# A change to a kernel

A Trainium2 kernel in Tile for eight cores. Each change is traced through the code before it is run; then its result is given, and at the end why.

## The inputs

The reference program's inputs, by name, type and shape, before any split over the cores:

~~~text
x: bfloat16 [64, 256, 256]
adj: bfloat16 [64, 256, 256]
L0_gnn_W_ioux: bfloat16 [512, 256]
L0_gnn_b_ioux: bfloat16 [512]
L0_gnn_W_iouh: bfloat16 [512, 256]
L0_gnn_b_iouh: bfloat16 [512]
L0_gnn_W_coux: bfloat16 [256, 256]
L0_gnn_b_coux: bfloat16 [256]
L0_gnn_W_couh: bfloat16 [256, 256]
L0_gnn_b_couh: bfloat16 [256]
L1_gnn_W: bfloat16 [256, 256]
L1_gnn_b: bfloat16 [256]
L2_gnn_Wv: bfloat16 [256, 256]
L2_gnn_bv: bfloat16 [256]
L2_gnn_Wk: bfloat16 [256, 256]
L2_gnn_bk: bfloat16 [256]
L2_gnn_Wq: bfloat16 [256, 256]
L2_gnn_bq: bfloat16 [256]
L2_gnn_Wo: bfloat16 [256, 256]
L2_gnn_bo: bfloat16 [256]
L3_gnn_Wq: bfloat16 [256, 256]
L3_gnn_bq: bfloat16 [256]
L3_gnn_Wk: bfloat16 [256, 256]
L3_gnn_bk: bfloat16 [256]
L3_gnn_Wv: bfloat16 [256, 256]
L3_gnn_bv: bfloat16 [256]
L3_gnn_Wo: bfloat16 [256, 256]
L3_gnn_bo: bfloat16 [256]
~~~

## The kernel

This version passes the check below. Lines that stand in the diff are not repeated here, as marked.

~~~python
# ... lines 1 to 4 stand in the diff
BF = mybir.dt.bfloat16
ALU = mybir.AluOpType
ACT = mybir.ActivationFunctionType
# ... lines 8 to 53 stand in the diff
                        pattern=[[-1, 128]], channel_multiplier=1)
        ones = cp.tile([128, 128], BF, name="ones")
        V.memset(ones[:], 1.0)
        warm = cp.tile([128, 1], BF, name="warm")
        S.activation(warm[:], ones[:, 0:1], ACT.Tanh)
        mhalf = cp.tile([128, 2], F32, name="mhalf")
        V.memset(mhalf[:], -0.5)
        e0 = cp.tile([128, 128], BF, name="e0")
# ... lines 62 to 74 stand in the diff
        for nm, ko in (("L0_gnn_W_coux", 2), ("L0_gnn_W_ioux", 4), ("L0_gnn_W_iouh", 4), ("L0_gnn_W_couh", 2),
                       ("L1_gnn_W", 2)):
            wnat[nm] = cp.tile([128, ko, 256], BF, name="n_" + nm)
        bt = cp.tile([128, 12], BF, name="bt")
        def ldb(b, ea, ex):
            ld(ea, ADJ[b][:], ins["adj"][b].rearrange("(c p) f -> p c f", p=128))
            ld(ex, X[b][:], ins["x"][b].rearrange("(c p) f -> p c f", p=128))
        ldb(0, nc.sync, nc.scalar)
        ldb(1, nc.sync, nc.scalar)
        ldw(nc.scalar, wnat["L0_gnn_W_coux"][:], "L0_gnn_W_coux")
        ldb(2, nc.sync, nc.sync)
        ldw(nc.scalar, wnat["L0_gnn_W_ioux"][:], "L0_gnn_W_ioux")
        ldb(3, nc.sync, nc.sync)
        for nm in ("L0_gnn_W_iouh", "L0_gnn_W_couh"):
            ldw(nc.scalar, wnat[nm][:], nm)
        for k, (nm, n) in enumerate((("L0_gnn_b_ioux", 4), ("L0_gnn_b_iouh", 4), ("L0_gnn_b_coux", 2),
                                     ("L0_gnn_b_couh", 2))):
            off = (0, 4, 8, 10)[k]
            ld(nc.scalar, bt[:, off:off + n], ins[nm].rearrange("(c p) -> p c", p=128))
        for b in range(4, 8):
            ldb(b, nc.sync, nc.sync)
        ldw(nc.sync, wnat["L1_gnn_W"][:], "L1_gnn_W")
        W = {}
        for nm in ("L2_gnn_Wv", "L2_gnn_Wk", "L2_gnn_Wq", "L2_gnn_Wo", "L3_gnn_Wv", "L3_gnn_Wk", "L3_gnn_Wq",
                   "L3_gnn_Wo"):
            W[nm] = cp.tile([128, 2, 256], BF, name="w_" + nm)
            ldw(nc.sync, W[nm][:], nm)
        b2 = cp.tile([128, 10], BF, name="b2")
        for k, nm in enumerate(("L2_gnn_bq", "L2_gnn_bk", "L3_gnn_bq", "L3_gnn_bk", "L3_gnn_bv")):
            ld(nc.sync, b2[:, 2 * k:2 * k + 2], ins[nm].rearrange("(c p) -> p c", p=128))
        for k, nm in enumerate(("L1_gnn_b", "L2_gnn_bv", "L2_gnn_bo", "L3_gnn_bo")):
            ld(nc.sync, brow[0:1, k, :], ins[nm].rearrange("(o f) -> o f", o=1))
        bg = cp.tile([128, 4], F32, name="bg")
        bc = cp.tile([128, 2], F32, name="bc")
        b2f = cp.tile([128, 10], F32, name="b2f")
        WT = {}
        for nm, src in wnat.items():
            WT[nm] = cp.tile([128, 2, src.shape[1] * 128], BF, name="t_" + nm)
        wgx, wgh = WT["L0_gnn_W_ioux"], WT["L0_gnn_W_iouh"]
        wcx, wch = WT["L0_gnn_W_coux"], WT["L0_gnn_W_couh"]
        w1 = WT["L1_gnn_W"]
        def wtrans(nm):
            src = wnat[nm]
            ko = src.shape[1]
            for k in range(2):
                p = ps([128, ko * 128], BF)
# ... lines 121 to 132 stand in the diff
        HT = [pp.tile([128, 2, 4, 128], BF, name=f"ht{g}") for g in range(2)]
        A0, LD, ADJTS, M01, RS, DIS, DCOL = [], [], [], [], [], [], []
        for b in range(8):
            A0.append(pp.tile([128, 2, 256], BF, name=f"a0{b}"))
            LD.append(pp.tile([128, 2, 128], BF, name=f"ld{b}"))
            ADJTS.append(pp.tile([128, 2, 256], BF, name=f"adjts{b}"))
            M01.append(pp.tile([128, 2, 256], BF, name=f"m01{b}"))
            RS.append(pp.tile([128, 256], BF, name=f"rs{b}"))
            DIS.append(pp.tile([128, 2], F32, name=f"dis{b}"))
        for k in range(2):
            DCOL.append(pp.tile([128, 2, 128], BF, name=f"dcol{k}"))
# ... lines 144 to 149 stand in the diff
            p = ps([128, 2, 256], BF)
            for j in range(2):
                for i in range(2):
# ... lines 153 to 159 stand in the diff
                    T.matmul(pd[:, i:i + 1], adjt[:, j, i * 128:(i + 1) * 128], ones[:, 0:1], start=(j == 0),
                             stop=(j == 1))
            dg = wp.tile([128, 2], F32, name="dg", bufs=4)
            V.tensor_scalar(dg[:], pd[:], 1e-30, None, ALU.max)
            nz = wp.tile([128, 2], F32, name="nz", bufs=4)
            V.tensor_scalar(nz[:], pd[:], 0.0, None, ALU.not_equal)
# ... lines 166 to 175 stand in the diff
                    T.transpose(p[:, d, c * 128:(c + 1) * 128], X[b][:, c, d * 128:(d + 1) * 128], ident[:])
            V.tensor_copy(XT[g][:, :, bi, :], p[:])
            pa = ps([128, 2, 256])
            for j in range(2):
                for i in range(2):
# ... lines 181 to 188 stand in the diff
                                pattern=[[-1, 128]], channel_multiplier=1)
            for c in range(2):
                blk = a0[:, c, c * 128:(c + 1) * 128]
                G.affine_select(out=ldt[:, c, :], in_=blk, compare_op=ALU.is_gt, fill=0.0, base=0,
                                pattern=[[1, 128]], channel_multiplier=-1)
            pu = ps([128, 2, 256])
            for c in range(2):
                for k in range(2):
                    T.matmul(pu[:, c, :], XT[g][:, k, bi, c * 128:(c + 1) * 128], wcx[:, k, :], start=(k == 0),
# ... lines 198 to 204 stand in the diff
                T.matmul(px[:, d, 0:128], X[b][:, 0, dd], udt[:, 0, :], start=True, stop=False)
                T.matmul(px[:, d, 0:128], X[b][:, 1, dd], a0[:, 1, 0:128], start=False, stop=True)
                T.matmul(px[:, d, 128:256], X[b][:, 1, dd], udt[:, 1, :], start=True, stop=True)
            S.copy(XP0[g][:, :, bi, :], px[:])
            pn = ps([128, 2, 256])
            T.matmul(pn[:, 0, :], udt[:, 0, :], X[b][:, 0, :], start=True, stop=False)
# ... lines 211 to 230 stand in the diff
                c, hf = divmod(t, 2)
                o64 = 64 * hf
                blk = slice(64 * t, 64 * t + 64)
                def gate_x(p, o0, wx):
                    for o in range(2):
                        oo = slice((o0 + o) * 128, (o0 + o + 1) * 128)
                        for k in range(2):
                            T.matmul(p[:, o, :], wx[:, k, oo], XT[g][:, k, :, blk], start=(o == 0 and k == 0),
                                     stop=False, skip_group_check=True)
                def gate_h(p, o0, wh, rhs, bias, scale):
                    s = lt((128, 2, 4, 64))
                    for o in range(2):
                        oo = slice((o0 + o) * 128, (o0 + o + 1) * 128)
                        for k in range(2):
                            T.matmul(p[:, o, :], wh[:, k, oo], rhs[:, k, :, :], start=False, stop=(k == 1),
                                     skip_group_check=True)
                        S.activation(s[:, o].rearrange("p b n -> p (b n)"), p[:, o, :], ACT.Tanh,
# ... lines 248 to 253 stand in the diff
                        b = 4 * g + bi
                        if c == 1:
                            T.matmul(xp[:, d, bi, :], H[g][:, bi, 0, dd], A0[b][:, 0, 128 + o64:128 + o64 + 64],
# ... lines 257 to 292 stand in the diff
        NVA = 4
        VA = [pp.tile([128, 2, 8, 33], BF, name=f"va{k}") for k in range(NVA)]
        for k in range(NVA):
            G.memset(VA[k][:], 1.0)
        def tail_consts():
            V.tensor_copy(b2f[:], b2[:])
            V.tensor_copy(b2v[:, :, 0:1], b2[:, 8:10].unsqueeze(2))
            pb = ps([128, 256])
            for k in range(2):
# ... lines 302 to 308 stand in the diff
            for c in range(2):
                V.bn_stats(st[:, c, :], y[:, c, :])
            for c in range(2):
                V.bn_aggr(mv[:, c, :], st[:, c, :])
# ... lines 313 to 319 stand in the diff
            return o
        def transpose_x(x):
            p = ps([128, 2, 256], BF)
            for d in range(2):
                for c in range(2):
                    T.transpose(p[:, d, c * 128:(c + 1) * 128], x[:, c, d * 128:(d + 1) * 128], ident[:])
            o = tt()
            V.tensor_copy(o[:], p[:])
            return o
        def tail(b):
# ... lines 330 to 338 stand in the diff
                    T.matmul(p[:, d, :], x1[:, j, d * 128:(d + 1) * 128], ADJTS[b][:, j, :], start=(j == 0),
# ... lines 340 to 364 stand in the diff
                for o in range(2):
                    for k in range(2):
                        T.matmul(p[:, o, :], W[w][:, k, o * 128:(o + 1) * 128], xt[:, k, :], start=(k == 0),
                                 stop=(k == 1))
                    S.activation(s[:, o, :], p[:, o, :], func, bias=b2f[:, bias + o:bias + o + 1])
# ... lines 370 to 395 stand in the diff
                S.activation(pr[:, i, :], sc[:, i, :], ACT.Exp, bias=nm_[:, i:i + 1], scale=-1.0,
                             accum_out=den[:, i:i + 1])
# ... lines 398 to 434 stand in the diff
                    T.matmul(p[:, c, :], xt[:, k, c * 128:(c + 1) * 128], W["L3_gnn_Wv"][:, k, :], start=(k == 0),
                             stop=(k == 1))
            va = VA[b % NVA]
# ... lines 438 to 444 stand in the diff
                        T.matmul(sps[h][:, j, :], k_[32 * h:32 * h + 32, hh, j * 128:(j + 1) * 128],
                                 q[32 * h:32 * h + 32, hh, :], start=True, stop=True)
                for h in range(4):
                    S.activation(pt[:, h], sps[h][:], ACT.Exp, scale=float(32 ** -0.5))
                for eng, h0, h1 in ((G, 0, 1 + hh), (V, 1 + hh, 4)):
# ... lines 450 to 458 stand in the diff
                    for j in range(2):
                        T.matmul(p[:, h, :], PR[h // 4][:, h % 4, j, i * 128:(i + 1) * 128], va[:, j, h, :],
                                 start=(j == 0), stop=(j == 1))
                rd = wp.tile([128, 8, 1], F32, name="rd", bufs=4)
# ... lines 463 to 500 stand in the diff
~~~

## The check

Each version is built for the chip and then run in the instruction-level simulator with its race detector on. The run must end, and the outputs must be finite and agree with the reference within bounds. A version can fail by a data race, a semaphore race, a deadlock, NaN or inf, wrong values, a read of memory that it has not written, or a refusal by the build. The simulator fills memory that was never written with NaN and refuses most reads of bytes that still belong to an earlier tile. Tile gives a tile its slot at its first write; tiles of one tag take their slots in the order in which the code first writes them, while other ready work may be reordered; a deadlock over slots is found when the kernel is built.

## Change 1, to the kernel above

~~~diff
--- before.py
+++ after.py
@@ -1,4 +1,3 @@
-import heapq
 import concourse.tile as tile
 from concourse import mybir
 F32 = mybir.dt.float32
@@ -8,46 +7,247 @@
 AX = mybir.AxisListType
 NEG = 9000000000000000.0
 GRP = [list(range(8))]
+class Buf:
+    def __init__(self, kind, shape, dtype, real=None, avail=0.0):
+        self.kind, self.shape, self.dtype, self.real, self.avail = kind, list(shape), dtype, real, avail
+        self.acc, self.left, self.slot, self.last_t = [], 0, None, None
+    def __getitem__(self, idx):
+        idx = idx if isinstance(idx, tuple) else (idx,)
+        box = []
+        for k, n in enumerate(self.shape):
+            s = idx[k] if k < len(idx) else slice(None)
+            box.append((s, s + 1) if isinstance(s, int) else s.indices(n)[:2])
+        return View(self, [("get", idx)], box)
+    def base(self):
+        if self.real is not None:
+            return self.real
+        ap = self.slot[:]
+        if self.kind == "ps" and self.dtype == BF:
+            ap = ap.bitcast(BF)
+        n = 1
+        for s in self.shape[1:]:
+            n *= s
+        ap = ap[:, 0:n]
+        if len(self.shape) > 2:
+            names = "abcd"[:len(self.shape) - 1]
+            ap = ap.rearrange("p (%s) -> p %s" % (" ".join(names), " ".join(names)),
+                              **dict(zip(names, self.shape[1:])))
+        return ap
+class View:
+    def __init__(self, buf, ops, box):
+        self.buf, self.ops, self.box = buf, ops, box
+    def _add(self, *op):
+        return View(self.buf, self.ops + [op], self.box)
+    def __getitem__(self, idx):
+        return self._add("get", idx)
+    def rearrange(self, *a, **k):
+        return self._add("call", "rearrange", a, k)
+    def unsqueeze(self, *a):
+        return self._add("call", "unsqueeze", a, {})
+    def broadcast_to(self, *a):
+        return self._add("call", "broadcast_to", a, {})
+    def ap(self):
+        x = self.buf.base()
+        for o in self.ops:
+            x = x[o[1]] if o[0] == "get" else getattr(x, o[1])(*o[2], **o[3])
+        return x
+    def free(self):
+        n = 1
+        for a, z in self.box[1:]:
+            n *= z - a
+        return n
+def overlap(x, y):
+    return all(a < d and c < b for (a, b), (c, d) in zip(x, y))
+class Op:
+    __slots__ = ("eng", "fn", "cost", "preds", "succs", "bufs", "prio", "npred", "ready", "end", "start", "views")
+class Plan:
+    def __init__(self, engines, slots):
+        self.eng, self.slots, self.ops, self.prio, self.gates = engines, slots, [], 0, []
+    def handle(self, e):
+        plan = self
+        class H:
+            def __getattr__(self, name):
+                return lambda *a, **k: plan.rec(e, name, a, k)
+        return H()
+    def rec(self, e, name, a, k):
+        out = k.get("out", a[0] if a else None)
+        writes = [out] + ([k["accum_out"]] if k.get("accum_out") is not None else [])
+        ins_ = [v for v in list(a) + list(k.values()) if isinstance(v, View) and all(v is not w for w in writes)]
+        if name == "tensor_tensor_reduce":
+            writes.append(a[-1])
+            ins_ = [v for v in ins_ if v is not a[-1]]
+        h = getattr(self.eng[e], name)
+        def fn():
+            h(*[x.ap() if isinstance(x, View) else x for x in a],
+              **{q: (x.ap() if isinstance(x, View) else x) for q, x in k.items()})
+        return self.add(e, fn, self.cost(e, name, a, k, out, ins_), ins_, writes)
+    def cost(self, e, name, a, k, out, ins_):
+        n = out.free()
+        if e == "T":
+            if name == "matmul":
+                kk = a[1].box[0]
+                return max(n * 0.507e-3, 0.033) / (4 if kk[1] - kk[0] == 32 else 1)
+            return 0.066
+        src = ins_[0].buf if ins_ else out.buf
+        psum = any(v.buf.kind == "ps" for v in ins_[:1]) or out.buf.kind == "ps"
+        ptr = sum(1 for v in ins_ if v.free() <= 2 and v is not ins_[0])
+        if e == "S":
+            return ((61 if psum else 112) + n) / 1200.0 + 0.093 * ptr
+        if e == "V":
+            allbf = all(v.buf.dtype == BF for v in ins_ if v.free() > 2) and out.buf.dtype == BF
+            if name in ("tensor_tensor", "tensor_add", "tensor_sub", "tensor_mul"):
+                acc = 2 if allbf and not any(v.buf.kind == "ps" for v in ins_) else 1
+            elif name == "tensor_scalar":
+                acc = 4 if allbf and not psum else 1
+            elif name == "tensor_copy":
+                acc = 2 if allbf else 1
+            else:
+                acc = 1
+            if name in ("bn_stats", "tensor_tensor_reduce", "tensor_reduce", "bn_aggr"):
+                n = ins_[0].free()
+            return (66 + n / acc) / 960.0 + 0.06 * ptr
+        if name == "tensor_tensor":
+            return 0.664 if n <= 2 else 0.089 + 2.26 * n / 1200.0 * (1.2 if out.buf.dtype != BF else 1)
+        return 0.09 + n / 1200.0
+    def add(self, e, fn, cost, reads, writes, extra=()):
+        o = Op()
+        o.eng, o.fn, o.cost, o.prio, o.views = e, fn, cost, (self.prio, len(self.ops)), None
+        preds = {}
+        i = len(self.ops)
+        out_buf = writes[0].buf if writes else None
+        def dep(j, lat):
+            if preds.get(j, -1) < lat:
+                preds[j] = lat
+        for v in reads:
+            for box, j, w in v.buf.acc:
+                if w and overlap(box, v.box):
+                    dep(j, 0.13 if self.ops[j].eng == e else 0.19)
+        for v in writes:
+            for box, j, w in v.buf.acc:
+                if overlap(box, v.box):
+                    dep(j, 0.0 if self.ops[j].eng == e else 0.12)
+        if e == "T":
+            if out_buf.last_t is not None:
+                dep(out_buf.last_t, 0.0)
+            out_buf.last_t = i
+        for v in reads:
+            v.buf.acc.append((v.box, i, False))
+        for v in writes:
+            v.buf.acc.append((v.box, i, True))
+        for j in self.gates + list(extra):
+            dep(j, 0.0)
+        o.bufs = []
+        o.ready = 0.0
+        for v in list(reads) + list(writes):
+            if v.buf not in o.bufs:
+                o.bufs.append(v.buf)
+                v.buf.left += 1
+            o.ready = max(o.ready, v.buf.avail)
+        o.preds, o.succs, o.npred, o.start, o.end = preds, [], len(preds), None, None
+        for j, lat in preds.items():
+            self.ops[j].succs.append((i, lat))
+        self.ops.append(o)
+        return i
+    def schedule(self):
+        ops, free_at = self.ops, {e: 0.0 for e in ("T", "S", "V", "G", "Q")}
+        slots = {k: [(0.0, n, s) for n, s in enumerate(v)] for k, v in self.slots.items()}
+        avail = {e: [] for e in free_at}
+        for i, o in enumerate(ops):
+            if o.npred == 0:
+                avail[o.eng].append(i)
+        order, left = [], len(ops)
+        while left:
+            best = None
+            for e, lst in avail.items():
+                cand = []
+                for i in lst:
+                    o = ops[i]
+                    t, need = max(o.ready, free_at[e]), {}
+                    for b in o.bufs:
+                        if b.real is None and b.slot is None:
+                            need[b.kind] = need.get(b.kind, 0) + 1
+                    ok = True
+                    for kind, n in need.items():
+                        fs = sorted(s[0] for s in slots[kind])
+                        if len(fs) < n:
+                            ok = False
+                            break
+                        t = max(t, fs[n - 1])
+                    if ok:
+                        cand.append((t, o.prio, i))
+                if cand:
+                    t0 = min(c[0] for c in cand)
+                    c = min((c for c in cand if c[0] <= t0 + 1e-9), key=lambda c: c[1])
+                    if best is None or (c[0], c[1]) < (best[0], best[1]):
+                        best = c
+            if best is None:
+                raise ValueError("no slot left: %d operations not placed %s %s" % (
+                    left, {k: len(v) for k, v in slots.items()},
+                    [(e, ops[i].prio, [b.kind for b in ops[i].bufs if b.real is None and b.slot is None])
+                     for e, lst in avail.items() for i in lst][:40]) + str({(id(b) % 9999, b.left, tuple(b.shape)): [
+                         (j, o.eng) for j, o in enumerate(ops) if b in o.bufs and o.start is None]
+                         for o in ops for b in o.bufs if b.kind == "ps" and b.slot is not None and b.left}))
+            t, _, i = best
+            o = ops[i]
+            for b in o.bufs:
+                if b.real is None and b.slot is None:
+                    fs = slots[b.kind]
+                    ok = [s for s in fs if s[0] <= t + 1e-9]
+                    s = min(ok)
+                    fs.remove(s)
+                    b.slot, b.sid = s[2], s[1]
+            o.start, o.end = t, t + o.cost
+            free_at[o.eng] = o.end
+            avail[o.eng].remove(i)
+            for j, lat in o.succs:
+                q = ops[j]
+                q.ready = max(q.ready, o.end + lat)
+                q.npred -= 1
+                if q.npred == 0:
+                    avail[q.eng].append(j)
+            for b in o.bufs:
+                b.left -= 1
+                b.last = max(getattr(b, "last", 0.0), o.end)
+                if b.left == 0 and b.real is None:
+                    slots[b.kind].append((b.last + 0.1, b.sid, b.slot))
+            order.append(i)
+            left -= 1
+        self.order = sorted(order, key=lambda i: (ops[i].start, order.index(i)) if False else ops[i].start)
+        return max(o.end for o in ops)
+    def emit(self):
+        for i in self.order:
+            self.ops[i].fn()
 def input_shard_spec():
     s = (("core_a", "core_b", "hbm"), None, None)
     return {"x": s, "adj": s}
 def kernel(tc, ins, outs):
     nc = tc.nc
     out = outs[0]
-    V, S, T, G = nc.vector, nc.scalar, nc.tensor, nc.gpsimd
     every = [nc.dram_tensor(f"every{b}", [8, 128, 512], BF) for b in range(8)]
     with (
-        tc.sbuf_pool(name="const", bufs=1) as cp,
-        tc.sbuf_pool(name="pers", bufs=1) as pp,
-        tc.sbuf_pool(name="work", bufs=2) as wp,
-        tc.sbuf_pool(name="tiles", bufs=30) as tp,
-        tc.sbuf_pool(name="ltiles", bufs=16) as lp,
-        tc.sbuf_pool(name="ftiles", bufs=6) as fp,
-        tc.sbuf_pool(name="ptiles", bufs=5) as ptp,
-        tc.psum_pool(name="ps", bufs=8) as psp,
+        tc.sbuf_pool(name="const", bufs=1) as cpool,
+        tc.psum_pool(name="ps", bufs=1) as pspool,
     ):
+        slots = {}
+        for kind, n, width, dt in (("t", 29, 512, BF), ("l", 14, 512, BF), ("f", 6, 512, F32), ("pt", 5, 2048, BF),
+                                   ("h", 6, 256, BF)):
+            slots[kind] = [cpool.tile([128, width], dt, name=f"slot_{kind}{k}") for k in range(n)]
+        slots["ps"] = [pspool.tile([128, 512], F32, name=f"bank{k}") for k in range(8)]
+        plan = Plan({"V": nc.vector, "S": nc.scalar, "T": nc.tensor, "G": nc.gpsimd}, slots)
+        V, S, T, G = (plan.handle(e) for e in "VSTG")
+        seq = [0]
+        class cp:
+            @staticmethod
+            def tile(shape, dt, name, bufs=0):
+                seq[0] += 1
+                return Buf("real", shape, dt, real=cpool.tile(list(shape), dt, name=f"{name}_{seq[0]}"))
+        pp = wp = cp
         def ps(shape, dt=F32):
-            return psp.tile(shape, dt, name="ps", tag="ps")
+            return Buf("ps", shape, dt)
         def tt(shape=(128, 2, 256)):
-            return tp.tile(list(shape), BF, name="t", tag="t")
+            return Buf("t", shape, BF)
         def lt(shape=(128, 2, 256)):
-            return lp.tile(list(shape), BF, name="l", tag="l")
-        def run(items):
-            heap, n = [], 0
-            for st, gen, fol in items:
-                heapq.heappush(heap, (st, n, gen, fol))
-                n += 1
-            while heap:
-                t, _, gen, fol = heapq.heappop(heap)
-                try:
-                    dt = next(gen)
-                except StopIteration:
-                    for d, g_, f_ in fol:
-                        heapq.heappush(heap, (t + d, n, g_, f_))
-                        n += 1
-                    continue
-                heapq.heappush(heap, (t + dt, n, gen, fol))
-                n += 1
+            return Buf("l", shape, BF)
         ident = cp.tile([128, 128], BF, name="ident")
         G.memset(ident[:], 1.0)
         G.affine_select(out=ident[:], in_=ident[:], compare_op=ALU.is_equal, fill=0.0, base=0,
@@ -62,13 +262,16 @@
         V.memset(e0[:], 0.0)
         V.memset(e0[0:1, :], 1.0)
         brow = cp.tile([128, 4, 256], BF, name="brow")
-        G.memset(brow[:], 0.0)
+        nc.gpsimd.memset(brow.real[:], 0.0)
         X, ADJ = [], []
         for b in range(8):
             X.append(pp.tile([128, 2, 256], BF, name=f"x{b}"))
             ADJ.append(pp.tile([128, 2, 256], BF, name=f"adj{b}"))
+        arrive = [2.0]
         def ld(eng, dst, src):
-            eng.dma_start(out=dst, in_=src)
+            eng.dma_start(out=dst.ap(), in_=src)
+            arrive[0] += 0.42 if dst.free() >= 256 else 0.15
+            dst.buf.avail = arrive[0]
         def ldw(eng, dst, nm):
             ld(eng, dst, ins[nm].rearrange("(c p) f -> p c f", p=128))
         wnat = {}
@@ -121,12 +324,10 @@
                 for o in range(ko):
                     T.transpose(p[:, o * 128:(o + 1) * 128], src[:, o, k * 128:(k + 1) * 128], ident[:])
                 V.tensor_copy(WT[nm][:, k, :], p[:])
-                yield 0.5
         def gate_bias():
             V.tensor_add(bg[:], bt[:, 0:4], bt[:, 4:8])
             V.tensor_scalar(bg[:], bg[:], 0.5, None, ALU.mult)
             V.tensor_add(bc[:], bt[:, 8:10], bt[:, 10:12])
-            yield 1
         XT = [pp.tile([128, 2, 4, 256], BF, name=f"xt{g}") for g in range(2)]
         XP0 = [pp.tile([128, 2, 4, 256], BF, name=f"xp0{g}") for g in range(2)]
         H = [pp.tile([128, 4, 2, 256], BF, name=f"h{g}") for g in range(2)]
@@ -144,6 +345,7 @@
         for g in range(2):
             G.memset(HT[g][:], 0.0)
             G.memset(DCOL[g][:], 0.0)
+        hready = []
         def prep(b):
             g, bi = divmod(b, 4)
             a0, ldt, adjts, m01, rs, dis = A0[b], LD[b], ADJTS[b], M01[b], RS[b], DIS[b]
@@ -153,7 +355,6 @@
                     T.transpose(p[:, j, i * 128:(i + 1) * 128], ADJ[b][:, i, j * 128:(j + 1) * 128], ident[:])
             adjt = lt()
             S.copy(adjt[:], p[:])
-            yield 1.5
             pd = ps([128, 2])
             for i in range(2):
                 for j in range(2):
@@ -166,10 +367,9 @@
             dinv = wp.tile([128, 2], F32, name="dinv", bufs=4)
             V.reciprocal(dinv[:], dg[:])
             V.tensor_mul(dinv[:], dinv[:], nz[:])
-            diag = wp.tile([128, 2, 128], BF, name="diag", bufs=3)
+            diag = Buf("h", [128, 2, 128], BF)
             for i in range(2):
                 V.tensor_scalar(diag[:, i, :], ident[:], dinv[:, i:i + 1], None, ALU.mult)
-            yield 1.5
             p = ps([128, 2, 256], BF)
             for d in range(2):
                 for c in range(2):
@@ -181,8 +381,7 @@
                     T.matmul(pa[:, j, i * 128:(i + 1) * 128], adjt[:, i, j * 128:(j + 1) * 128], diag[:, i, :],
                              start=True, stop=True)
             S.copy(a0[:], pa[:])
-            yield 1.5
-            udt = wp.tile([128, 2, 128], BF, name="ud", bufs=4)
+            udt = Buf("h", [128, 2, 128], BF)
             for c in range(2):
                 blk = a0[:, c, c * 128:(c + 1) * 128]
                 G.affine_select(out=udt[:, c, :], in_=blk, compare_op=ALU.is_ge, fill=0.0, base=0,
@@ -198,7 +397,6 @@
                              stop=(k == 1))
             th = lt()
             S.activation(th[:], pu[:], ACT.Tanh, scale=0.5)
-            yield 1.5
             px = ps([128, 2, 256])
             for d in range(2):
                 dd = slice(d * 128, (d + 1) * 128)
@@ -211,20 +409,18 @@
             T.matmul(pn[:, 0, :], a0[:, 1, 0:128], X[b][:, 1, :], start=False, stop=True)
             T.matmul(pn[:, 1, :], udt[:, 1, :], X[b][:, 1, :], start=True, stop=True)
             V.scalar_tensor_tensor(H[g][:, bi, :, :], pn[:], 0.5, th[:], ALU.mult, ALU.add)
-            yield 6
+            hready.append(len(plan.ops) - 1)
             G.tensor_tensor(dis[:], dg[:], mhalf[:], ALU.pow)
             G.tensor_tensor(dis[:], dis[:], nz[:], ALU.mult)
             V.tensor_scalar(m01[:], adjt[:], 0.0, None, ALU.is_gt)
             for j in range(2):
                 V.tensor_scalar(adjts[:, j, :], adjt[:, j, :], dis[:, j:j + 1], None, ALU.mult)
-            yield 2
             dcol = DCOL[b % 2]
             V.tensor_copy(dcol[:, :, 0:1], dis[:].unsqueeze(2))
             pr = ps([128, 256])
             for j in range(2):
                 T.matmul(pr[:], dcol[:, j, :], adjt[:, j, :], start=(j == 0), stop=(j == 1))
             S.copy(rs[:], pr[:])
-            yield 1
         def l0(g):
             for ph in range(8):
                 t = ph // 2
@@ -248,6 +444,8 @@
                                      bias=bias[:, o0 + o:o0 + o + 1], scale=scale)
                     return s
                 xp = ps([128, 2, 4, 64])
+                first = len(plan.ops)
+                plan.gates = hready[4 * g:4 * g + 4] if ph == 0 else [cfirst]
                 for d in range(2):
                     dd = slice(d * 128, (d + 1) * 128)
                     for bi in range(4):
@@ -257,36 +455,42 @@
                                      start=True, stop=False)
                         T.matmul(xp[:, d, bi, :], H[g][:, bi, c, dd], LD[b][:, c, o64:o64 + 64], start=(c == 0),
                                  stop=True)
+                plan.gates = []
                 xps = lt((128, 2, 4, 64))
                 V.tensor_add(xps[:], xp[:], XP0[g][:, :, :, blk])
                 pr_ = ps([128, 2, 256])
+                plan.gates = [first] + ([trfirst] if ph else [])
+                first = len(plan.ops)
                 gate_x(pr_, 0, wgx)
-                yield 1.9
+                plan.gates = []
                 r = gate_h(pr_, 0, wgh, xps, bg, 0.5)
                 V.tensor_scalar(r[:], r[:], 0.5, 0.5, ALU.mult, ALU.add)
                 q = lt((128, 2, 4, 64))
                 V.tensor_mul(q[:], r[:], xps[:])
-                yield 1.6
                 pz = ps([128, 2, 256])
+                plan.gates = [first]
+                first = len(plan.ops)
                 gate_x(pz, 2, wgx)
+                plan.gates = []
                 z = gate_h(pz, 2, wgh, xps, bg, 0.5)
                 V.tensor_scalar(z[:], z[:], 0.5, 0.5, ALU.mult, ALU.add)
                 pc = ps([128, 2, 256])
+                plan.gates = [first]
+                cfirst = len(plan.ops)
                 gate_x(pc, 0, wcx)
-                yield 1.2
+                plan.gates = []
                 hc = gate_h(pc, 0, wch, q, bc, 1.0)
                 dd_ = lt((128, 2, 4, 64))
                 V.tensor_sub(dd_[:], xps[:], hc[:])
                 V.tensor_mul(dd_[:], dd_[:], z[:])
                 V.tensor_add(HT[g][:, :, :, o64:o64 + 64], dd_[:], hc[:])
-                yield 2.6
                 p = ps([128, 4, 256], BF)
+                trfirst = len(plan.ops)
                 for bi in range(4):
                     for d in range(2):
                         T.transpose(p[:, bi, d * 128:(d + 1) * 128], HT[g][:, d, bi, :], ident[:])
                 S.copy(H[g][o64:o64 + 64, 0:2, c, :], p[o64:o64 + 64, 0:2, :])
                 V.tensor_copy(H[g][o64:o64 + 64, 2:4, c, :], p[o64:o64 + 64, 2:4, :])
-                yield 1.7
         bo3 = cp.tile([128, 256], BF, name="bo3")
         b2v = cp.tile([128, 2, 128], BF, name="b2v")
         G.memset(b2v[:], 0.0)
@@ -302,7 +506,6 @@
                 T.matmul(pb[:], b2v[:, k, :], W["L3_gnn_Wo"][:, k, :], start=(k == 0), stop=False)
             T.matmul(pb[:], e0[:], brow[:, 3, :], start=False, stop=True)
             V.tensor_copy(bo3[:], pb[:])
-            yield 1
         def layernorm(y):
             st = wp.tile([128, 2, 6], F32, name="st", bufs=6)
             mv = wp.tile([128, 2, 2], F32, name="mv", bufs=6)
@@ -313,7 +516,6 @@
             rstd = wp.tile([128, 2], F32, name="rstd", bufs=6)
             G.tensor_scalar(rstd[:], mv[:, :, 1], 1e-5, None, ALU.add)
             G.tensor_tensor(rstd[:], rstd[:], mhalf[:], ALU.pow)
-            yield 2.2
             o = tt()
             for c in range(2):
                 V.tensor_scalar(o[:, c, :], y[:, c, :], mv[:, c, 0:1], rstd[:, c:c + 1], ALU.subtract, ALU.mult)
@@ -330,9 +532,7 @@
             g, bi = divmod(b, 4)
             y = tt()
             G.tensor_tensor(y[:], X[b][:], H[g][:, bi], ALU.add)
-            yield 1.2
-            x1 = yield from layernorm(y)
-            yield 1
+            x1 = layernorm(y)
             p = ps([128, 2, 256])
             for d in range(2):
                 for j in range(2):
@@ -340,25 +540,21 @@
                              stop=(j == 1))
             axt = tt()
             S.copy(axt[:], p[:])
-            mneg = fp.tile([128, 2, 256], F32, name="f", tag="f")
+            mneg = Buf("f", [128, 2, 256], F32)
             G.tensor_scalar(mneg[:], ADJ[b][:], -1.0, NEG, ALU.add, ALU.mult)
-            yield 1.6
             p = ps([128, 2, 256])
             for i in range(2):
                 ii = slice(i * 128, (i + 1) * 128)
-                T.matmul(p[:, i, :], RS[b][:, ii], brow[:, 0, :], start=True, stop=False)
                 for k in range(2):
-                    T.matmul(p[:, i, :], axt[:, k, ii], w1[:, k, :], start=False, stop=(k == 1))
+                    T.matmul(p[:, i, :], axt[:, k, ii], w1[:, k, :], start=(k == 0), stop=False)
+                T.matmul(p[:, i, :], RS[b][:, ii], brow[:, 0, :], start=False, stop=True)
             t = tt()
             for i in range(2):
                 S.activation(t[:, i, :], p[:, i, :], ACT.Relu, scale=DIS[b][:, i:i + 1])
             y = tt()
             G.tensor_tensor(y[:], t[:], x1[:], ALU.add)
-            yield 3
-            x2 = yield from layernorm(y)
-            yield 1
+            x2 = layernorm(y)
             xt = transpose_x(x2)
-            yield 1.2
             def proj_T(w, bias, func):
                 p = ps([128, 2, 256])
                 s = tt()
@@ -370,26 +566,24 @@
                 return s
             q = proj_T("L2_gnn_Wq", 0, ACT.Relu)
             k_ = proj_T("L2_gnn_Wk", 2, ACT.Relu)
-            yield 2
-            p = ps([128, 2, 256])
-            for c in range(2):
-                T.matmul(p[:, c, :], e0[:], brow[:, 1, :], start=True, stop=False)
+            p = ps([128, 2, 256])
+            for c in range(2):
                 for k in range(2):
-                    T.matmul(p[:, c, :], xt[:, k, c * 128:(c + 1) * 128], W["L2_gnn_Wv"][:, k, :], start=False,
-                             stop=(k == 1))
+                    T.matmul(p[:, c, :], xt[:, k, c * 128:(c + 1) * 128], W["L2_gnn_Wv"][:, k, :], start=(k == 0),
+                             stop=False)
+                T.matmul(p[:, c, :], e0[:], brow[:, 1, :], start=False, stop=True)
             v = tt()
             S.activation(v[:], p[:], ACT.Relu)
             p = ps([128, 2, 256])
             for i in range(2):
                 for k in range(2):
                     T.matmul(p[:, i, :], q[:, k, i * 128:(i + 1) * 128], k_[:, k, :], start=(k == 0), stop=(k == 1))
-            sc = fp.tile([128, 2, 256], F32, name="f", tag="f")
+            sc = Buf("f", [128, 2, 256], F32)
             V.tensor_mul(sc[:], p[:], ADJ[b][:])
             nm_ = wp.tile([128, 2], F32, name="nm", bufs=4)
             for i in range(2):
                 V.tensor_tensor_reduce(sc[:, i, :], sc[:, i, :], mneg[:, i, :], -1.0, 3e38, ALU.add, ALU.min,
                                        nm_[:, i:i + 1])
-            yield 2.5
             den = wp.tile([128, 2], F32, name="den", bufs=4)
             pr = tt()
             for i in range(2):
@@ -398,37 +592,30 @@
             V.reciprocal(den[:], den[:])
             for i in range(2):
                 V.tensor_scalar(pr[:, i, :], pr[:, i, :], den[:, i:i + 1], None, ALU.mult)
-            yield 1.8
             p = ps([128, 2, 256], BF)
             for j in range(2):
                 for i in range(2):
                     T.transpose(p[:, j, i * 128:(i + 1) * 128], pr[:, i, j * 128:(j + 1) * 128], ident[:])
             prt = tt()
             V.tensor_copy(prt[:], p[:])
-            yield 1.2
             p = ps([128, 2, 256])
             for d in range(2):
                 for j in range(2):
                     T.matmul(p[:, d, :], v[:, j, d * 128:(d + 1) * 128], prt[:, j, :], start=(j == 0), stop=(j == 1))
             at = tt()
             S.copy(at[:], p[:])
-            yield 1.6
-            p = ps([128, 2, 256])
-            for i in range(2):
-                T.matmul(p[:, i, :], e0[:], brow[:, 2, :], start=True, stop=False)
+            p = ps([128, 2, 256])
+            for i in range(2):
                 for k in range(2):
-                    T.matmul(p[:, i, :], at[:, k, i * 128:(i + 1) * 128], W["L2_gnn_Wo"][:, k, :], start=False,
-                             stop=(k == 1))
+                    T.matmul(p[:, i, :], at[:, k, i * 128:(i + 1) * 128], W["L2_gnn_Wo"][:, k, :], start=(k == 0),
+                             stop=False)
+                T.matmul(p[:, i, :], e0[:], brow[:, 2, :], start=False, stop=True)
             y = tt()
             V.scalar_tensor_tensor(y[:], p[:], 0.0, x2[:], ALU.max, ALU.add)
-            yield 2
-            x3 = yield from layernorm(y)
-            yield 1
+            x3 = layernorm(y)
             xt = transpose_x(x3)
-            yield 1.2
             q = proj_T("L3_gnn_Wq", 4, ACT.Identity)
             k_ = proj_T("L3_gnn_Wk", 6, ACT.Identity)
-            yield 2
             p = ps([128, 2, 256])
             for c in range(2):
                 for k in range(2):
@@ -438,7 +625,7 @@
             V.tensor_copy(va[:, :, :, 0:32], p[:].rearrange("p c (h e) -> p c h e", h=8))
             PR = []
             for hh in range(2):
-                pt = ptp.tile([128, 4, 2, 256], BF, name="pt", tag="pt")
+                pt = Buf("pt", [128, 4, 2, 256], BF)
                 sps = [ps([128, 2, 256]) for _ in range(4)]
                 for j in range(2):
                     for h in range(4):
@@ -450,9 +637,7 @@
                     eng.tensor_tensor(pt[:, h0:h1], pt[:, h0:h1],
                                       M01[b][:].unsqueeze(1).broadcast_to([128, h1 - h0, 2, 256]), ALU.mult)
                 PR.append(pt)
-                yield 2.5
             on = tt()
-            yield 1.5
             for i in range(2):
                 p = ps([128, 8, 33])
                 for h in range(8):
@@ -463,38 +648,50 @@
                 V.reciprocal(rd[:], p[:, :, 32:33])
                 V.tensor_mul(on[:, i, :].rearrange("p (h e) -> p h e", h=8), p[:, :, 0:32],
                              rd[:].broadcast_to([128, 8, 32]))
-            yield 2
             ot = transpose_x(on)
-            yield 1.2
-            p = ps([128, 2, 256])
-            for i in range(2):
-                T.matmul(p[:, i, :], e0[:], bo3[:], start=True, stop=False)
+            p = ps([128, 2, 256])
+            for i in range(2):
                 for k in range(2):
-                    T.matmul(p[:, i, :], ot[:, k, i * 128:(i + 1) * 128], W["L3_gnn_Wo"][:, k, :], start=False,
-                             stop=(k == 1))
+                    T.matmul(p[:, i, :], ot[:, k, i * 128:(i + 1) * 128], W["L3_gnn_Wo"][:, k, :], start=(k == 0),
+                             stop=False)
+                T.matmul(p[:, i, :], e0[:], bo3[:], start=False, stop=True)
             y = tt()
             V.tensor_add(y[:], p[:], x3[:])
-            yield 1.5
-            x4 = yield from layernorm(y)
-            with tc.collective(replica_groups=GRP, shared_outs=[every[b][:]], sems=1) as cc:
-                (recv,) = cc.sems
-                inc = cc.remote_dma_broadcast_einops(every[b][:], x4[:].rearrange("p c f -> p (c f)"),
-                                                     remote_sem=recv, repeat="R p f -> S R p f")
-                cc.wait_inc(recv, inc, acquire=[every[b][:]])
-            dst = out[:].rearrange("(r b) (c p) f -> b c r p f", b=8, p=128)
-            for c in range(2):
-                nc.sync.dma_start(out=dst[b, c], in_=every[b][:, :, c * 256:(c + 1) * 256])
-            yield 1
-        def chain(*gs):
-            for g_ in gs:
-                yield from g_
-        STEP = 11.0
-        items = [(0.5 * b, prep(b), []) for b in range(4)]
-        items += [(1.4, wtrans("L0_gnn_W_coux"), [])]
-        items += [(3.0, chain(wtrans("L0_gnn_W_ioux"), wtrans("L0_gnn_W_iouh"), wtrans("L0_gnn_W_couh"),
-                              gate_bias()), [])]
-        items += [(10.0, l0(0), [(STEP * k, tail(k), []) for k in range(4)])]
-        items += [(10.0 + 2 * k, prep(4 + k), []) for k in range(4)]
-        items += [(24.0, l0(1), [(4 * STEP + STEP * k, tail(4 + k), []) for k in range(4)])]
-        items += [(30.0, chain(wtrans("L1_gnn_W"), tail_consts()), [])]
-        run(items)
+            x4 = layernorm(y)
+            def send():
+                with tc.collective(replica_groups=GRP, shared_outs=[every[b][:]], sems=1) as cc:
+                    (recv,) = cc.sems
+                    inc = cc.remote_dma_broadcast_einops(every[b][:], x4[:].ap().rearrange("p c f -> p (c f)"),
+                                                         remote_sem=recv, repeat="R p f -> S R p f")
+                    cc.wait_inc(recv, inc, acquire=[every[b][:]])
+                dst = out[:].rearrange("(r b) (c p) f -> b c r p f", b=8, p=128)
+                for c in range(2):
+                    nc.sync.dma_start(out=dst[b, c], in_=every[b][:, :, c * 256:(c + 1) * 256])
+            plan.add("G", send, 0.3, [x4[:]], [])
+        plan.prio = 0
+        wtrans("L0_gnn_W_coux")
+        for b in range(4):
+            prep(b)
+        for nm in ("L0_gnn_W_ioux", "L0_gnn_W_iouh", "L0_gnn_W_couh"):
+            wtrans(nm)
+        gate_bias()
+        plan.prio = 1
+        l0(0)
+        plan.prio = 2
+        for b in range(4, 8):
+            prep(b)
+        plan.prio = 3
+        l0(1)
+        plan.prio = 4
+        wtrans("L1_gnn_W")
+        tail_consts()
+        last = []
+        for b in range(8):
+            plan.prio = 5 + b
+            plan.gates = [last[b - 4]] if b >= 4 else []
+            tail(b)
+            last.append(len(plan.ops) - 1)
+        print("estimate", plan.schedule())
+        with tc.manual_schedule(engines={mybir.EngineType.PE, mybir.EngineType.Activation, mybir.EngineType.DVE,
+                                         mybir.EngineType.Pool}):
+            plan.emit()
~~~

### Trace

1. Hunks in order.
 - `heapq` goes; `Buf`, `View`, `Op` and `Plan` arrive, a Python recorder and list scheduler.
 - The pools shrink to `cpool` and `pspool`. Slots: t 29, l 14, f 6, pt 5, h 6, and eight PSUM tiles `bank0..7`.
 - `cp`, `pp` and `wp` become one allocator giving a fresh tile per call.
 - `brow` is cleared by a direct `nc.gpsimd.memset`. `ld` uses `dst.ap()` and sets `avail`.
 - Every `yield` goes. `diag` and `udt` become kind "h". `hready` and `plan.gates` appear in `prep` and `l0`.
 - In four `tail` projections the bias matmul moves from first to last.
 - The collective becomes `send`, added as a "G" op. All planned ops are emitted under `tc.manual_schedule`.

2. Recorder reads and writes. `out = k.get("out", a[0] if a else None)` is the write, and other `View` arguments are reads. `accum_out` is added to the writes and removed from the reads by identity. `tensor_tensor_reduce` passes `nm_[:, i:i + 1]` last, and `writes.append(a[-1])` covers it. `affine_select(out=ident[:], in_=ident[:])` builds two View objects, so the read is kept. Matmul reads a[1] and a[2]. Nothing is lost.

3. Are the boxes too small anywhere? A box is taken from the first index only; later `rearrange`, `unsqueeze` and `broadcast_to` leave it, so it can only be too wide. `H[g][o64:o64 + 64, 0:2, c, :]` gives the partition box 0-64 or 64-128, and `H[g][:, bi, c, dd]` overlaps both. This closes.

4. Loads versus planned writes. DMAs are emitted at trace time, planned ops later. A planned memset on a loaded buffer would erase the load. `brow` is the one buffer both cleared and loaded, and it uses `nc.gpsimd.memset(brow.real[:], 0.0)`, emitted before the loads. `ones`, `e0`, `b2v`, `VA`, `HT` and `DCOL` are not DMA targets. `b2v` gets its memset recorded before the `tail_consts` copy.

5. Record order against meaning. The sequence is `wtrans("L0_gnn_W_coux")`, prep 0-3, other transposes, `gate_bias`, `l0(0)`, prep 4-7, `l0(1)`, `wtrans("L1_gnn_W")`, `tail_consts`, tails. `wcx` is written before `pu` reads it, `bg` and `bc` before `l0`, `w1`, `b2f` and `bo3` before the tails. Each RAW edge has its writer recorded first.

6. Does emission respect edges? `emit` walks ops by `start`. A successor's ready is at least `o.end + lat`, and every cost is above 0, so predecessors start strictly earlier. Ties keep placement order. With one global order, every Tile wait points backward, so queue order cannot form a cycle.

7. Slot reuse. A slot returns at `b.last + 0.1` once `left == 0`, where `left` counts every op on the buffer. The next owner starts at or after that, so it is emitted after all old accesses. The slot is one long-lived tile, so Tile sees WAR and WAW on it. First trip: `bank0` goes to the first `ps`, is read by its evacuation, then taken again. Ranges: [128,4,256] BF is 1024 elements, 2048 bytes after `bitcast(BF)`; [128,8,33] F32 is 1056 bytes; pt is 4·2·256 = 2048 elements, matching width 2048.

8. PSUM bits. `last_t` chains every T op on one buffer in recorded order, so in `gate_x` the op with `start=(o == 0 and k == 0)` stays first. The Trainium skill's PSUM page says first_mm clears the bits of the bank, so o=1 overwrites on first touch and then adds. In `xp`, each later start follows a finished group. Does moving the bias break a group? Now `start=(k == 0), stop=False` for both k, then bias `start=False, stop=True`: one start, three terms, the same sum. Row-tiled `sps[h]` matmuls keep a separate bank per h, and a bank is handed on only after its Exp read.

9. Same bank, two engines: `S.activation(s[:, o]..., p[:, o, :])` beside T writing o=1. Both go through one bank tile, and Tile orders same-bank engine pairs within a tensor by emission order. This closes.

10. Gates. At ph 0, `hready[4 * g:4 * g + 4]` has four entries, since the matching preps were recorded. `cfirst` and `trfirst` are evaluated only for ph > 0. Each `first` is updated after the gate list is set, so no op depends on itself. Tails 4-7 gate on `last[b - 4]`, the send index.

11. SBUF in bytes. Constants and persistent tiles come to about 109,952. Slots: 29·1024 + 14·1024 + 6·2048 + 5·4096 + 6·512 = 79,872. Unpooled small tiles, at 32-byte padding: prep 24·32, layernorm 32·128, nm/den 16·32, rd 16·32, 5,888 in all. Total is about 195,700, against about 208 KiB = 212,992. The old layout is near 194,900. This fits.

12. Slot starvation raises `no slot left`. pt: four tails at a time need two each, with 5 slots; all four holding one leaves a fifth for one tail to finish. f: mneg plus sc, 4 + 2, advances. t: at q/k/v a tail holds x2, xt, q, k_, v and perhaps one more, about 24 of 29. l: two groups of about six, or one group with four adjt and four th, reaches 14. h: a diag frees after `pa`, so 6 advances.

13. Banks: could tails fill all eight with `sps` waiting for pt? Two tails at hh=1 hold four each; the one with the fifth pt runs its Exps and frees its own four. A bank freed by a late tail being taken by another waiting tail is conceivable. Priority order and staggered arrival favour the lowest tail; the printed lines do not show the greedy trajectory, so this stays a residual risk.

14. `send`: reads x4, whose slot is next written by an op emitted afterwards, leaving Tile to see the WAR. Every core runs the same deterministic plan, so Pool queues match and the receive waits meet equal sends. SP's output DMAs follow each wait.

15. Forecast: dependencies, bits, shapes and space close. The riskiest new access is reuse of a bank or slot by a new buffer, closed by `slots[b.kind].append((b.last + 0.1, b.sid, b.slot))` plus emission by `start`. The remaining doubt is slot starvation in the greedy plan. A pass is expected.

Verdict before the run: it passes the check (chance of passing: 75 in 100).

### Result

The version passed the check.

## Why change 1 passed

A near version read memory that it had not written, or went out of bounds:

~~~text
concourse.bass_interp.WorkerFailure: Worker process crashed during simulation: 1 (exit code 1), 2 (exit code 1), 3 (exit code 1), 4 (exit code 1), 5 (exit code 1), 6 (exit code 1), 7 (exit code 1), 8 (exit code 1)
Worker 1 raised RuntimeError: Attempt to read data for sbuf tensor t_L0_gnn_W_coux_41_251 (id: 106) accessed memory that's uninitialized
(The other workers' errors are in this exception's `raised`, and on stderr.)
~~~

From that version to this one:

~~~diff
--- before.py
+++ after.py
@@ -11,5 +11,5 @@
     def __init__(self, kind, shape, dtype, real=None, avail=0.0):
         self.kind, self.shape, self.dtype, self.real, self.avail = kind, list(shape), dtype, real, avail
-        self.acc, self.left, self.slot = [], 0, None
+        self.acc, self.left, self.slot, self.last_t = [], 0, None, None
     def __getitem__(self, idx):
         idx = idx if isinstance(idx, tuple) else (idx,)
@@ -115,4 +115,5 @@
         preds = {}
         i = len(self.ops)
+        out_buf = writes[0].buf if writes else None
         def dep(j, lat):
             if preds.get(j, -1) < lat:
@@ -126,4 +127,8 @@
                 if overlap(box, v.box):
                     dep(j, 0.0 if self.ops[j].eng == e else 0.12)
+        if e == "T":
+            if out_buf.last_t is not None:
+                dep(out_buf.last_t, 0.0)
+            out_buf.last_t = i
         for v in reads:
             v.buf.acc.append((v.box, i, False))
@@ -665,8 +670,7 @@
             plan.add("G", send, 0.3, [x4[:]], [])
         plan.prio = 0
+        wtrans("L0_gnn_W_coux")
         for b in range(4):
             prep(b)
-            if b == 0:
-                wtrans("L0_gnn_W_coux")
         for nm in ("L0_gnn_W_ioux", "L0_gnn_W_iouh", "L0_gnn_W_couh"):
             wtrans(nm)
~~~

The change replaces Tile's own choice of instruction order with a recorder, and the recorder knows only the accesses that the code records, in the order in which it records them. The easiest place to break is `prep(0)`, whose matmul into `pu` reads `wcx[:, k, :]`. In the near version `wtrans("L0_gnn_W_coux")` is recorded under `if b == 0:` after `prep(0)`. The reads then find no write in `v.buf.acc` and get no edge to it. The copy `V.tensor_copy(WT[nm][:, k, :], p[:])`, recorded later as a write over the same boxes, gets an edge to the reads instead, so they are emitted before it. Its message names `t_L0_gnn_W_coux`, the tile behind `wcx`, as uninitialized. Here the call stands before the loop, so the reads depend on the copy. That rule comes from the code, and the message confirms it.

The near version differs in a second way: it lacks `last_t`. The chain `dep(out_buf.last_t, 0.0)` keeps TensorE writes to one buffer in recorded order. Within `gate_x` the first matmul, `start=(o == 0 and k == 0)`, clears the bits for the whole bank, as the Trainium skill's PSUM page says, yet its box overlaps only o=0. Without the chain no edge keeps an o=1 matmul behind it; placed before it, an o=1 matmul would lose its bits. No run shows that fault by itself.

On a chip. No chip run of this version is shown, and a pass in the simulator leaves that open.

The trace in hindsight. Step 5 decided it: `wcx` is written before `pu` reads it. Step 8 closed the bank order by `last_t`. Step 3 holds: a box can only be too wide. Step 10 is false in "Each `first` is updated after the gate list is set": for `xp`, `first = len(plan.ops)` stands before `plan.gates`; that list does not use `first`, so the conclusion holds. Step 12's "h: a diag frees after `pa`, so 6 advances" is not a proof: `udt` takes slots of the same kind and is left uncounted. Steps 12 and 13 rested on guesses about the greedy trajectory; the result settles that no slot ran out. Step 11's total recounts from the printed shapes to 195,712 bytes, and the build accepted it.

To carry over. When a kernel is moved onto a recorder that derives edges from recorded accesses, check that every producer is recorded before its first reader, and that matmuls into one buffer of a bank keep their recorded order even where their boxes do not overlap.
